# Two-layer graph attention, then eight-head attention, over 16 graphs

A Trainium2 kernel in raw Bass, and a series of changes to it. Each change is traced through the code, then its result is given.

Each of 16 graphs passes through two single-head layers (slots `"L"`) and then eight heads (slots `"H"`), with softmax over masked scores, residuals and layer norms; large products use fp16 high and low parts. `program` gives PE, ACT and DVE the same list of tiles: four prologue blocks, a loop of 14 bodies of 40 tiles, and a tail of 52. PE issues scores, transposes and the jobs of the tables, DVE masks scores and forms low parts, ACT exponentiates and copies, Pool finishes the layer norms, and SP issues most transfers. Three PSUM banks hold scores (`ps_s`), two hold transposed tiles (`ps_t`) and three hold job products (`ps_j`), whose last users `occupy` records. Counting semaphores order the engines, and each wait names the count that the needed instruction reaches.

## The inputs

The reference program's inputs, by name, type and shape:

~~~text
x: float32 [16, 512, 256]
adj: int32 [16, 512, 512]
L0_gnn_Wq: float32 [2, 128, 256]
L0_gnn_bq: float32 [2, 128]
L0_gnn_Wk: float32 [2, 128, 256]
L0_gnn_bk: float32 [2, 128]
L0_gnn_Wc: float32 [2, 256, 256]
L0_gnn_ln_g: float32 [2, 256]
L0_gnn_ln_b: float32 [2, 256]
L1_gnn_Wq: float32 [256, 256]
L1_gnn_bq: float32 [256]
L1_gnn_Wk: float32 [256, 256]
L1_gnn_bk: float32 [256]
L1_gnn_Wv: float32 [256, 256]
L1_gnn_bv: float32 [256]
L1_gnn_Wo: float32 [256, 256]
L1_gnn_bo: float32 [256]
L1_gnn_gamma: float32 [256]
L1_gnn_beta: float32 [256]
~~~

## The kernel

This version passes the check below. Parts that the changes do not touch are left out, as marked.

~~~python
from contextlib import ExitStack
import concourse.bass as bass
from concourse import mybir
P = 128
NB, N, D = 16, 512, 256
F = 128
H, HD = 8, 32
NT = N // P
DC = D // P
LN_EPS = 1e-5
L0_SCALE = float(F) ** -0.5 / 256
L1_SCALE = float(HD) ** -0.5 / 256
MASKED = -1e33
UP = 16.0
NONE_LEFT = 1e28
SUM_FLOOR = 0.5
LOOP_SLOTS = [("H", 3, "i"), ("H", 4, "i"), ("H", 5, "i"), ("L", 0, "i+2"), ("H", 6, "i"), ("H", 7, "i"),
              ("H", 0, "i+1"), ("H", 1, "i+1"), ("H", 2, "i+1"), ("L", 1, "i+2")]
LOOPS = NB - 2
LOOP_TILES = len(LOOP_SLOTS) * NT
TAIL_SLOTS = [("H", h, "i") for h in range(3, 8)] + [("H", h, "i+1") for h in range(8)]
AHEAD = 4
SBANKS = 3
LOOP_JOBS = [
    ("AV", (0, 1), "i+1", 1, (0, 0, 1, 1)),
    ("N", None, "i+1", 1, (3,)),
    ("M", None, "i+2", 0, (1,)),
    ("OG", (2, 0), "i", 0, (3, 5, 7)),
    ("R", None, "i", 0, (5,)),
    ("M", None, "i+2", 1, (5,)),
    ("QK", (1, 0), "i+2", 0, (4, 6)),
    ("XW", (2, 1), "i+2", 0, (8, 10)),
    ("QH", (0, 2), "i+1", 0, (12, 13)),
    ("AV", (1, 0), "i+2", 0, (14, 15, 16, 17)),
    ("QH", (2, 1), "i+1", 1, (18, 19)),
    ("N", None, "i+2", 0, (18,)),
    ("R", None, "i", 1, (22,)),
    ("OG", (0, 2), "i", 1, (22, 24, 26)),
    ("QK", (1, 2), "i+2", 1, (27, 28)),
    ("XW", (0, 1), "i+2", 1, (30, 31)),
    ("WO", (2, 0), "i", 0, (33, 34)),
    ("V", (1, 2), "i+1", 0, (36, 37)),
]
PRO_BLOCKS = [
    (3, [("L", 0, 0), ("L", 0, 1)], [("S", None, 0, 0), ("QK", (0, 1), 0, 0)],
     [("QK", (2, 0), 1, 0, (0, 0)), ("XW", (1, 2), 0, 0, (1, 1)), ("M", None, 1, 0, (0,)), ("M", None, 1, 1, (0,)),
      ("AV", (0, 1), 0, 0, (2, 3, 4, 5)), ("N", None, 0, 0, (5,)), ("B", (2, 0), 0, 0, (5,)),
      ("W", None, 0, 1, (6,)), ("XW", (1, 2), 1, 0, (6, 7)), ("AV", (0, 1), 1, 0, (7, 7, 7, 7)), ("N", None, 1, 0, (7,))]),
    (3, [("L", 1, 0)], [("QK", (2, 0), 0, 1)],
     [("XW", (1, 2), 0, 1, (0, 0)), ("W", None, 0, 2, (1,)), ("AV", (0, 1), 0, 1, (2, 3, 3, 3)), ("N", None, 0, 1, (3,))]),
    (3, [("L", 1, 1)], [("QK", (2, 0), 1, 1)],
     [("XW", (1, 2), 1, 1, (0, 0)), ("QH", (0, 1), 0, 0, (3, 3)), ("QH", (2, 0), 0, 1, (3, 3))]),
    (4, [("H", 0, 0), ("H", 1, 0), ("H", 2, 0)], [], [("V", (1, 2), 0, 0, (4, 6))]),
]
TAIL_JOBS = [
    ("AV", (0, 1), "i+1", 1, (0, 0, 1, 1)),
    ("R", None, "i", 0, (2,)),
    ("N", None, "i+1", 1, (3,)),
    ("OG", (2, 0), "i", 0, (3, 4, 6)),
    ("QH", (1, 2), "i+1", 0, (7, 8)),
    ("QH", (0, 1), "i+1", 1, (10, 11)),
    ("OG", (2, 0), "i", 1, (18, 20, 21)),
    ("R", None, "i", 1, (18,)),
    ("V", (1, 2), "i+1", 0, (22, 23)),
    ("WO", (0, 1), "i", 0, (25, 27)),
    ("R", None, "i+1", 0, (34,)),
    ("OG", (2, 0), "i+1", 0, (35, 37, 40)),
    ("R", None, "i+1", 1, (51,)),
    ("OG", (1, 2), "i+1", 1, (51, 51, 51)),
    ("WO", (0, 1), "i+1", 0, (51, 51)),
]
PRO_TILES = NT * sum(len(slots) for _, slots, _, _ in PRO_BLOCKS)
PARTS = {"AV": 4, "OG": 3, "R": 1, "N": 1, "S": 1, "B": 1, "W": 1, "M": 1}
DVE_TILES, LAST_DVE_TILES = (3,), (1, 3)
def graph_attention(nc, x, adj, l0, l1, out):
    fp32, fp16, bf16, i32 = mybir.dt.float32, mybir.dt.float16, mybir.dt.bfloat16, mybir.dt.int32
    ALU, ACT = mybir.AluOpType, mybir.ActivationFunctionType
# ... lines 78 to 81 left out
    with ctx:
        def sb(name, shape, dt=fp32):
            return ctx.enter_context(nc.sbuf_tensor(name, shape, dt))
        def sem(name):
            return ctx.enter_context(nc.semaphore(name))
# ... lines 87 to 138 left out
        r_wide = ot[:, 1].rearrange("p (t h d) -> p t h d", t=NT, h=4)
        stats = {s: sb(f"stats_{s}", [P, NT, 6]) for s in "LF"}
        moments = {s: sb(f"moments_{s}", [P, NT, 2]) for s in "LF"}
        minus_mean = {s: sb(f"minus_mean_{s}", [P, NT]) for s in "LF"}
        var_eps = {s: sb(f"var_eps_{s}", [P, NT]) for s in "LF"}
        rstd = {s: sb(f"rstd_{s}", [P, NT]) for s in "LF"}
        shift_wide = rb[:].rearrange("p (l c n) -> p l c n", l=2, c=DC)
        bo1 = ot[:, 1, 0:D]
        adj_spare = mask_h[:].rearrange("p t n -> p (t n)").bitcast(i32).rearrange("p (t n) -> p t n", t=2)
        raw_flat = pt_h[:].rearrange("p h t n -> p (h t n)")
        raw, at = {}, 0
        for name, width in (("wq0", 2 * DC * F), ("wk0", 2 * DC * F), ("wc0", 2 * DC * D),
                            ("wq1", DC * D), ("wk1", DC * D), ("wv1", DC * D)):
            raw[name] = raw_flat[:, at:at + width]
            at += width
        ps_s = [ctx.enter_context(nc.psum_tensor(f"ps_s{n}", [P, N], fp32)) for n in range(SBANKS)]
        ps_t = [ctx.enter_context(nc.psum_tensor(f"ps_t{n}", [P, NT, P], fp32)) for n in range(2)]
        ps_j = [ctx.enter_context(nc.psum_tensor(f"ps_j{n}", [P, N], fp32)) for n in range(3)]
        bounce = nc.dram_tensor("bounce", [DC, 4, HD, 4, N], fp16).ap()
        weights_in = sem("weights_in")
        ident_zero, ident_in, half_in = sem("ident_zero"), sem("ident_in"), sem("half_in")
        mean_in, bo_added, bx1_hi = sem("mean_in"), sem("bo_added"), sem("bx1_hi")
        pt_lo_ready, xw_hi = sem("pt_lo_ready"), sem("xw_hi")
        x_in, x1_in, adj_in = sem("x_in"), sem("x1_in"), sem("adj_in")
        mask0_ready, mask1_ready = sem("mask0_ready"), sem("mask1_ready")
        maskh_ready = [sem(f"maskh{r}_ready") for r in range(NT)]
        scores_done, masked, exps = sem("scores_done"), sem("masked"), sem("exps")
        transposed, copied_act, copied_dve = sem("transposed"), sem("copied_act"), sem("copied_dve")
        done = {j: sem(f"{j}_done") for j in
                ("QK", "AV", "XW", "Q", "K", "V", "O", "RB", "WO")}
        xs_hi, xs_ready, ys_hi, ys_ready = sem("xs_hi"), sem("xs_ready"), sem("ys_hi"), sem("ys_ready")
        xt_in, xt2_in = sem("xt_in"), sem("xt2_in")
        qk_hi, qk_ready, xw_ready, v_ready = sem("qk_hi"), sem("qk_ready"), sem("xw_ready"), sem("v_ready")
# ... lines 172 to 194 left out
        FIRST = 2
# ... lines 196 to 198 left out
        N_BIASES_IN = 3
        N_WEIGHTS_IN = 2 + 2 * 3
        def slots_before(i):
            return sum(len(slots) for _, slots, _, _ in PRO_BLOCKS) + len(LOOP_SLOTS) * i
        LAST_SLOTS = slots_before(LOOPS) + len(TAIL_SLOTS) - H
        def nth(b, l):
            if isinstance(b, int) and b + l == 1:
                return 2 if l else 1
            return 2 * b + l
        def l_buffer(b, l):
            return 1 if isinstance(b, int) and (b, l) == (1, 0) else l
        def q_and_k(b, l):
            if isinstance(b, int) and (b, l) == (1, 0):
                return xt2[:, 0], xt2[:, 1]
            return qt0[:], kt0[:]
        def by_dve(q, r):
            return r in (LAST_DVE_TILES if isinstance(q, int) and q >= LAST_SLOTS else DVE_TILES)
        def copied(q, r):
            mine = [t for t in range(NT) if by_dve(q, t) == by_dve(q, r)]
            before = q * (len(DVE_TILES) if by_dve(q, r) else NT - len(DVE_TILES))
            if isinstance(q, int) and q >= LAST_SLOTS:
                more = (q - LAST_SLOTS) * (len(LAST_DVE_TILES) - len(DVE_TILES))
                before += more if by_dve(q, r) else -more
            return copied_dve if by_dve(q, r) else copied_act, before + mine.index(r) + 1
        def scores_bank(pos):
            return pos % SBANKS if pos < LOOP_TILES - 1 else 1
        def scores_since(pos):
            return next(d for d in range(1, LOOP_TILES) if scores_bank((pos - d) % LOOP_TILES) == scores_bank(pos))
        def x_tile(b):
            return x2 if isinstance(b, int) and b == 1 else x0
        def x_loaded(b):
            if early(b, 2):
                return (x_in, 16) if b == 0 else (x1_in, 16)
            return x_in, 16 * b
        def early(count, n):
            return isinstance(count, int) and count < n
        def settle(eng):
            eng.sem_inc(waits_passed, 1)
        def program(walk, loop):
            q, last = 0, {}
            for n, (ahead, slots, pre, jobs) in enumerate(PRO_BLOCKS):
                after = ("H", 3, 0) if n == len(PRO_BLOCKS) - 1 else None
                b_ = block(q, slots, pre=pre, jobs=jobs, last=last, after=after, at=q * NT - PRO_TILES, ahead=ahead,
                           prev=PRO_BLOCKS[n - 1][1][-1] if n else None)
                walk(b_)
                q += len(slots)
                last = b_.in_bank
            from_prologue = last
            def named(rows, i):
                graph_of = {"i": i, "i+1": i + 1, "i+2": i + 2}
                return [tuple(graph_of.get(v, v) if isinstance(v, str) else v for v in row) for row in rows]
            def before_loop_body(i):
                return {bank: from_prologue.get(bank, ()) + occupants
                        for bank, occupants in block(0, (), jobs=named(LOOP_JOBS, i - 1)).in_bank.items()}
            with loop(0, LOOPS) as i:
                walk(block(slots_before(i), named(LOOP_SLOTS, i), jobs=named(LOOP_JOBS, i),
                           last=before_loop_body(i), before=True, after=("H", 3, i + 1), prev=("L", 1, i + 1)))
            i = LOOPS
            walk(block(slots_before(i), named(TAIL_SLOTS, i), jobs=named(TAIL_JOBS, i),
                       last=before_loop_body(i), before=True, prev=("L", 1, i + 1)))
        class block:
            def __init__(self, q0, slots, pre=(), jobs=(), last=(), before=False, after=None, at=0, ahead=AHEAD, prev=None):
                self.q0, self.slots, self.before, self.after, self.at = q0, slots, before, after, at
                self.n, self.ahead, self.prev = len(slots) * NT, ahead, prev
                self.in_bank = dict(last)
                self.pre, self.jobs = [], {}
                for name, banks, b, l in pre:
                    self.pre += [(name, banks, b, l, half, self.occupy(name, banks, b, l, half))
                                 for half in range(PARTS.get(name, 2))]
                ordered = sorted((k, n, half) for n, row in enumerate(jobs) for half, k in enumerate(row[4]))
                for k, n, half in ordered:
                    name, banks, b, l, _ = jobs[n]
                    self.jobs.setdefault(k, []).append(
                        (name, banks, b, l, half, self.occupy(name, banks, b, l, half)))
            def occupy(self, name, banks, b, l, half):
                if banks is None:
                    return ()
                if name == "B":
                    before = sum((self.in_bank.get(bank, ()) for bank in banks), ())
                    self.in_bank.update({bank: ((name, b, l, 0),) for bank in banks})
                    return before
                side = half // 2 if name in ("AV", "OG") else half
                before = self.in_bank.get(banks[side], ())
                self.in_bank[banks[side]] = ((name, b, l, side),)
                return before
            def tile(self, k):
                s, r = k // NT, k % NT
                if s < 0:
                    return None if self.prev is None else (self.q0 + s, r, *self.prev, None)
                pos = (self.at + k) % LOOP_TILES
                if s < len(self.slots):
                    return (self.q0 + s, r, *self.slots[s], pos)
                return None if self.after is None else (self.q0 + s, r, *self.after, pos)
            def tiles_at(self, k, ahead):
                first = not self.before and k == 0
                ks = range(0 if first else k + ahead, k + ahead + 1)
                return [t for t in map(self.tile, ks) if t is not None]
            def slot_of(self, kind, n, b):
                for s, (kind_, n_, b_) in enumerate(self.slots):
                    same_graph = b is b_ or (isinstance(b, int) and isinstance(b_, int) and b == b_)
                    if (kind_, n_) == (kind, n) and same_graph:
                        return self.q0 + s
                return self.q0 - 1
            def late_jobs(self, k):
                got = list(self.jobs.get(k - 1, ()))
                return got + (list(self.jobs.get(k, ())) if k >= self.n - 1 else [])
        PART_PAIRS = ((0, 0), (0, 1), (1, 0))
# ... lines 306 to 310 left out
        split_weights += [[
            (raw["wq1"], lambda a: wq1[:, a].rearrange("p c f -> p (c f)")),
            (raw["wk1"], lambda a: wk1[:, a].rearrange("p c f -> p (c f)")),
            (raw["wv1"], lambda a: wv1[:, a].rearrange("p c f -> p (c f)")),
        ]]
        blk = ctx.enter_context(nc.Block())
        @blk.sync
        def _(sp):
            def load_adj(b, h):
                if not early(b, 1):
                    sp.wait_ge(mask0_ready, 2 * b + h)
                    settle(sp)
                dst = adj_spare if early(b, 1) and h == 1 else adj_t[:]
                sp.dma_start(dst, adj_v[b][:, 2 * h:2 * h + 2]).then_inc(adj_in, 16)
            def load_raw(name, src, done_in):
                sp.dma_start(raw[name].rearrange("p (c e) -> p c e", c=DC),
                             src.rearrange("(c p) e -> p c e", p=P)).then_inc(done_in, 16)
            def load_layer(l, done_in):
                for name, src, width in (("wq0", l0["Wq"], F), ("wk0", l0["Wk"], F), ("wc0", l0["Wc"], D)):
                    sp.dma_start(raw[name][:, l * DC * width:(l + 1) * DC * width].rearrange("p (c f) -> p c f", c=DC),
                                 src[l].rearrange("(c p) f -> p c f", p=P)).then_inc(done_in, 16)
            def load_x(b):
                if not early(b, 2):
                    sp.wait_ge(y_ready["L"], 2 * nth(0 if early(b, 3) else b - 1, 0) + 2)
                    settle(sp)
                sp.dma_start(x_tile(b)[:], x_v[b]).then_inc(x_loaded(b)[0], 16)
            def turn_x(b, l):
                L = nth(b, l)
                if l == 0:
                    sp.wait_ge(xs_ready, b + 1)
                else:
                    sp.wait_ge(ys_ready, nth(b, 0) + 1)
                settle(sp)
                if early(b, 2) and l == 1:
                    sp.wait_ge(done["XW"], 2 * L)
                    settle(sp)
                elif not early(b, 2):
                    sp.wait_ge(done["XW"], 2 * (L - 1))
                    settle(sp)
                if not early(L, 1):
# ... lines 351 to 355 left out
            def turn_x2(b):
                sp.wait_ge(ys_ready, nth(b, 1) + 1)
                settle(sp)
                if not early(b, 1):
                    sp.wait_ge(done["V"], 2 * b)
                    settle(sp)
                    sp.wait_ge(done["K"], DC * b)
                    settle(sp)
                sp.dma_start_transpose(xt2[:].rearrange("p a c (t n) -> p (a c t) n", n=P),
                                       ys[:].rearrange("p a c t k -> p (a c t k)")).then_inc(xt2_in, 16)
            def copy_mask1(b):
                if not early(b, 1):
                    for r in range(NT):
                        sp.wait_ge(maskh_ready[r], 16 * b)
                        settle(sp)
                sp.wait_ge(mask0_ready, 2 * (b + 1))
                settle(sp)
                sp.dma_start(mask_a1[:], mask_a0[:]).then_inc(mask1_ready, 16)
            def copy_maskh(b, tiles, each, rows=range(NT)):
                for r in rows:
                    sp.wait_ge(masked, tiles + each * (r + 1))
                    settle(sp)
                    sp.wait_ge(mask1_ready, 16 * (b + 1))
                    settle(sp)
                    sp.dma_start(mask_h[:, r], mask_a1[:, r]).then_inc(maskh_ready[r], 16)
# ... lines 381 to 399 left out
            for dst, src in ((bq0, l0["bq"]), (bk0, l0["bk"])):
                sp.dma_start(dst[:], src).then_inc(biases0_in, 16)
            load_adj(0, 0)
            load_adj(0, 1)
            load_x(1)
            turn_x(0, 0)
            for dst, src in ((gain_c[:].rearrange("p l c -> p (l c)"), l0["g_c"]),
                             (shift_c[:].rearrange("p l c -> p (l c)"), l0["b_c"])):
                sp.dma_start(dst, src).then_inc(weights1_in, 16)
            load_layer(1, weights1_in)
            for name, src in (("wq1", l1["Wq"]), ("wk1", l1["Wk"]), ("wv1", l1["Wv"])):
                load_raw(name, src, weights1_in)
            turn_x(1, 0)
            for dst, src in ((bq1, l1["bq"]), (bk1, l1["bk"])):
                sp.dma_start(dst[:], src).then_inc(biases_in, 16)
            sp.dma_start(bv1[:], l1["bv"].partition_broadcast(P)).then_inc(biases_in, 16)
            copy_mask1(0)
# ... lines 417 to 426 left out
            turn_x(1, 1)
            sp.wait_ge(masked, 3 * NT)
            settle(sp)
            copy_mask1(1)
# ... lines 431 to 460 left out
            for t in range(NT):
                sp.wait_ge(last_rows, t + 1)
                sp.dma_start(out_v[NB - 1][:, t], y_f[:, t]).then_inc(last_stored, 16)
            sp.wait_ge(last_stored, 16 * NT)
        @blk.gpsimd
        def _(pool):
# ... lines 467 to 472 left out
            def rstd_of(s, c):
                pool.wait_ge(moments_ready[s], c + 1)
                pool.tensor_tensor(rstd[s][:], var_eps[s][:], minus_half[:], ALU.pow).then_inc(rstd_ready[s], 1)
            def gain_and_shift(s, c, y, norm, dst):
                g = gain[:, norm:norm + 1, :].to_broadcast([P, NT, D])
                h = shift[:, norm:norm + 1, :].to_broadcast([P, NT, D])
                pool.tensor_tensor(dst[:], y[:], g, ALU.mult).then_inc(gained[s], 1)
                pool.wait_ge(gained[s], c + 1)
                pool.tensor_tensor(dst[:], dst[:], h, ALU.add).then_inc(ln_done[s], 1)
            def split(src, dst, high, ready, n):
                src = src[:].rearrange("p t (c k) -> p c t k", c=DC)
                pool.tensor_copy(dst[:, 0], src).then_inc(high, 1)
                pool.wait_ge(high, n + 1)
                pool.tensor_tensor(dst[:, 1], src, dst[:, 0], ALU.subtract).then_inc(ready, 1)
            def split_x(b):
                pool.wait_ge(*x_loaded(b))
                settle(pool)
                if not early(b, 1):
                    pool.wait_ge(xt_in, 16 * (nth(b - 1, 0) + 1))
                    settle(pool)
                split(x_tile(b), xs, xs_hi, xs_ready, b)
            def split_y(b, l):
                rstd_of("L", nth(b, l))
                pool.wait_ge(normed["L"], nth(b, l) + 1)
                settle(pool)
                if l == 0 and early(b, 2):
                    if b == 1:
                        pool.wait_ge(xt_in, 16 * (nth(0, 1) + 1))
                        settle(pool)
                elif l == 1 and early(b, 1):
                    pool.wait_ge(xt_in, 16 * (nth(1, 1) + 1))
                    settle(pool)
                else:
                    pool.wait_ge(xt2_in, 16 * b)
                    settle(pool)
                    if l == 1:
                        pool.wait_ge(xt_in, 16 * (nth(b, 1) + 1))
                        settle(pool)
                split(y_l, ys, ys_hi, ys_ready, nth(b, l))
            def layer_norm_l0(b, l, dst):
                split_y(b, l)
                gain_and_shift("L", nth(b, l), y_l, l, dst)
            def residual(b):
                pool.wait_ge(ln_done["L"], 2 * NB if isinstance(b, int) and b == NB - 1 else 2 * b + 3)
                settle(pool)
                pool.tensor_copy(y_f[:], x2[:]).then_inc(xres_ready, 1)
            def finish(b):
                rstd_of("F", b)
                pool.wait_ge(rstd_ready["F"], b + 1)
                settle(pool)
                for t in range(NT):
                    last = pool.tensor_scalar(y_f[:, t], y_f[:, t], minus_mean["F"][:, t:t + 1],
                                              rstd["F"][:, t:t + 1], ALU.add, ALU.mult)
                last.then_inc(normed["F"], 1)
                pool.wait_ge(normed["F"], b + 1)
                gain_and_shift("F", b, y_f, 2, y_f)
                pool.wait_ge(ln_done["F"], b + 1)
                pool.dma_start(out_v[b], y_f[:]).then_inc(out_stored, 16)
                pool.wait_ge(out_stored, 16 * (b + 1))
# ... lines 532 to 540 left out
            split_x(2)
            pool.wait_ge(y_ready["L"], 2 * nth(0, 1) + 2)
            settle(pool)
            pool.wait_ge(gained["L"], nth(1, 0) + 1)
            pool.tensor_tensor(x1[:], y_f[:], shift[:, 0:1, :].to_broadcast([P, NT, D]), ALU.add)\
                .then_inc(ln_done["L"], 1)
            layer_norm_l0(0, 1, x2)
            with pool.Fori(0, LOOPS - 1) as i:
# ... lines 549 to 563 left out
        def _(pe):
            def bank(index, occupants):
                for name, b, l, half in occupants:
                    if name == "B":
                        pe.wait_ge(bias_ready, 1)
                    if name == "QK":
                        pe.wait_ge(qk_ready, 2 * nth(b, l) + half + 1)
                    if name == "XW":
                        pe.wait_ge(xw_ready, 2 * nth(b, l) + half + 1)
                    if name == "AV":
                        pe.wait_ge(y_ready["L"], 2 * nth(b, l) + half + 1)
                    if name == "QH":
                        pe.wait_ge(lo_ready["QK"[half]], DC * b + l + 1)
                    if name == "V":
                        pe.wait_ge(v_ready, 2 * b + half + 1)
# ... lines 579 to 582 left out
                return ps_j[index]
            def scores(q, r, kind, n, b, pos):
                n_tile = NT * q + r
                dst = ps_s[scores_bank(pos)][:]
                since = scores_since(pos)
                if not early(n_tile, since):
                    pe.wait_ge(masked, n_tile - since + 1)
                if kind == "L":
                    if r == 0:
                        pe.wait_ge(qk_ready, 2 * nth(b, n) + 2)
                    q_t, k_t = q_and_k(b, n)
                    for n_, (a, c) in enumerate(PART_PAIRS):
                        last = pe.matmul(dst, q_t[:, a, r * P:(r + 1) * P], k_t[:, c],
                                         start=n_ == 0, stop=n_ == 2)
                    last.then_inc(scores_done, 1)
                else:
                    if r == 0 and n % 4 == 0:
                        pe.wait_ge(stacked[n // 4], 16 * 8 * (b + 1))
                    pe.matmul(dst, stack[:, n, 0, r * P:(r + 1) * P], stack[:, n, 1, :],
                              start=True, stop=True).then_inc(scores_done, 1)
            def split_product(dst, lhs, rhs, chunks=DC, more=False):
                terms = [(a, c, e) for e in range(chunks) for a, c in PART_PAIRS]
                for n, (a, c, e) in enumerate(terms):
                    last = pe.matmul(dst, lhs(a, e), rhs(c, e), start=n == 0,
                                     stop=n == len(terms) - 1 and not more)
                return last
            def transposes(q, r, kind, n, b, pos, before_last):
                pe.wait_ge(exps, NT * q + r + 1)
                if before_last is not None and before_last[2] == "L":
                    r_, l, b_ = before_last[1], before_last[3], before_last[4]
                    pe.wait_ge(pt_lo_ready, NT * nth(b_, l) + r_ + 1)
                if not early(NT * q + r, 2):
                    pe.wait_ge(*(copied(q, r - 2) if r >= 2 else copied(q - 1, r + 2)))
                for t in range(NT):
                    last = pe.transpose(ps_t[r % 2][:, t], probs[:, r, t * P:(t + 1) * P], ident[:])
                last.then_inc(transposed, 1)
            def job(name, banks, b, l, half, before, blk_):
                L = nth(b, l)
                if name == "B":
                    wide, sums = (ps_j[bank][:] for bank in banks)
                    def shift_through(n, w, c0, shift_n):
                        for c in range(DC):
                            last = pe.matmul(sums[:, n:n + 1], w(c)[:, c0:c0 + P],
                                             shift_c[:, shift_n, c:c + 1], start=c == 0, stop=c == DC - 1)
                        return last
# ... lines 628 to 640 left out
                if name == "QK":
# ... lines 642 to 646 left out
                    last = split_product(out_bank[:], lambda a, c: w[:, a, l, c], lambda a, c: xt[:, l_buffer(b, l), a, c])
                    last.then_inc(done["QK"], 1)
                if name == "AV":
                    r = half
# ... lines 651 to 655 left out
                    last = split_product(out_bank[:, at:at + D], lambda a, t: pt_l[:, a, t, r * P:(r + 1) * P],
                                         lambda a, t: xw[:, a, t], NT)
                    last.then_inc(done["AV"], 1)
                if name == "XW":
                    pe.wait_ge(xt_in, 16 * (L + 1))
                    out_bank = bank(banks[half], before)
                    for t in range(2):
# ... lines 663 to 665 left out
                        if l == 1:
                            last = pe.matmul(out_bank[:, t * D:(t + 1) * D], mean_64[:], bx1[:],
                                             start=False, stop=True)
                    last.then_inc(done["XW"], 1)
                if name == "QH":
                    pe.wait_ge(xt2_in, 16 * (b + 1))
# ... lines 672 to 676 left out
                    last = split_product(out_bank[:], lambda a, c: w[:, a, c, l * P:(l + 1) * P],
                                         lambda a, c: xt2[:, a, c])
                    last.then_inc(done["QK"[half]], 1)
                if name == "V":
                    pe.wait_ge(xt2_in, 16 * (b + 1))
# ... lines 682 to 687 left out
                if name == "OG":
                    g, r = l, half
                    if r < 2:
                        for tile in range(2 * r, 2 * r + 2):
                            pe.wait_ge(*copied(blk_.slot_of("H", 4 * g + 3, b), tile))
                        if r == 0:
                            pe.wait_ge(v_ready, 2 * b + 2)
# ... lines 695 to 709 left out
                if name == "WO":
                    pe.wait_ge(ot_ready, FIRST + 2 * b + 2)
                    out_bank = bank(banks[half], before)
                    for t in range(2):
                        at = (2 * half + t) * P
                        for g in range(2):
                            last = pe.matmul(out_bank[:, t * D:(t + 1) * D], ot[:, g, at:at + P], wo1[:, g],
                                             start=g == 0, stop=g == 1)
                    last.then_inc(done["WO"], 1)
            def walk(b_):
                for j in b_.pre:
                    job(*j, b_)
                for k in range(b_.n):
                    ahead = b_.tiles_at(k, b_.ahead)
                    if k == 0 and not b_.before:
                        for t in ahead:
                            scores(*t)
                        ahead = []
                    transposes(*b_.tile(k), b_.tile(k - 2))
                    for t in ahead:
                        scores(*t)
                    for j in b_.jobs.get(k, ()):
                        job(*j, b_)
            pe.sem_inc(done["RB"], FIRST)
            pe.wait_ge(ident_in, 1)
            pe.wait_ge(mean_in, 1)
            program(walk, pe.Fori)
        @blk.scalar
        def _(act):
            def exp(q, r, kind, n, b, pos):
                tile = NT * q + r
                act.wait_ge(masked, tile + 1)
                if not early(tile, 4):
                    act.wait_ge(transposed, tile - 3)
                nm, total = (nm_l, sum_l) if kind == "L" else (nm_h, sum_h)
                n = l_buffer(b, n) if kind == "L" else n
                act.activation(probs[:, r], masked_s[:, r], ACT.Exp, bias=nm[:, n, r:r + 1], scale=-1.0,
                               accum_out=total[:, n, r:r + 1]).then_inc(exps, 1)
            def copy_tile(q, r, kind, n, b, pos):
                act.wait_ge(transposed, NT * q + r + 1)
                dst = (pt_l[:, 0] if kind == "L" else pt_h[:, n % 4])[:, :, r * P:(r + 1) * P]
                act.activation(dst, ps_t[r % 2][:], ACT.Copy).then_inc(copied_act, 1)
            def job(name, banks, b, l, half, before, blk_):
                L = nth(b, l)
                if name == "S":
                    act.wait_ge(weights0_in, 16 * N_WEIGHTS0_IN)
                    for full, part in split_weights[0]:
                        act.activation(part(0), full, ACT.Copy, scale=UP).then_inc(weights_hi, 1)
                    act.wait_ge(bias0_ready, 1)
                if name == "W":
                    act.wait_ge(scaled, l)
                    for full, part in split_weights[l]:
                        act.activation(part(0), full, ACT.Copy, scale=UP).then_inc(weights_hi, 1)
                    act.wait_ge(bias_ready, 1)
                if name == "R":
                    act.wait_ge(r_h_ready, 2 * b + l + 1)
                    act.wait_ge(done["RB"], FIRST + 2 * b + l)
                    act.activation(r_wide.rearrange("p t h d -> p h t d"),
                                   r_h[:].unsqueeze(3).to_broadcast([P, 4, NT, HD]), ACT.Copy)\
                        .then_inc(r_wide_ready, 1)
                if banks is None or name == "B":
                    return
                bank = ps_j[banks[half % 2]][:]
                if name == "QK":
                    act.wait_ge(done["QK"], 2 * L + half + 1)
                    dst, bias = q_and_k(b, l)[half], (bq0, bk0)[half]
                    act.activation(dst[:, 0], bank, ACT.Identity, bias=bias[:, l:l + 1]).then_inc(qk_hi, 1)
                if name == "XW":
                    act.wait_ge(done["XW"], 2 * L + half + 1)
                    act.activation(xw[:, 0, 2 * half:2 * half + 2].rearrange("p t e -> p (t e)"), bank, ACT.Copy,
                                   scale=1 / UP)\
                        .then_inc(xw_hi, 1)
                if name == "QH":
                    act.wait_ge(done["QK"[half]], DC * b + l + 1)
                    if not early(b, 1):
                        act.wait_ge(bounced[l], 16 * b)
                    bias = (bq1, bk1)[half]
                    act.activation(parts[:, l, 2 * half], bank, ACT.Identity, bias=bias[:, l:l + 1])\
                        .then_inc(hi_ready["QK"[half]], 1)
                if name == "OG" and half == 2:
                    g = l
                    act.wait_ge(done["RB"], FIRST + 2 * b + g + 1)
                    act.wait_ge(ot_ready, FIRST + 2 * b + g)
                    act.activation(rb[:], ps_j[banks[1]][:], ACT.Copy).then_inc(rb_ready, 1)
            def walk(b_):
                for j in b_.pre:
                    job(*j, b_)
                for k in range(b_.n):
                    for t in b_.tiles_at(k, b_.ahead - 2):
                        exp(*t)
                    copy_now(b_, k)
                    for j in b_.late_jobs(k):
                        job(*j, b_)
            def copy_now(b_, k):
                t = b_.tile(k)
                if not by_dve(*t[:2]):
                    copy_tile(*t)
# ... lines 807 to 809 left out
        def _(dve):
            def mask(q, r, kind, n, b, pos):
                tile = NT * q + r
                dve.wait_ge(scores_done, tile + 1)
                if not early(tile, 4):
                    dve.wait_ge(exps, tile - 3)
                if kind == "L":
                    if r == 0:
# ... lines 818 to 824 left out
                dve.tensor_tensor_reduce(out=masked_s[:, r], in0=ps_s[scores_bank(pos)][:], in1=m[:, r], scale=-scale,
                                         scalar=NONE_LEFT, op0=ALU.add, op1=ALU.min,
                                         accum_out=nm[:, n, r:r + 1]).then_inc(masked, 1)
            def copy_tile(q, r, kind, n, b, pos):
                dve.wait_ge(transposed, NT * q + r + 1)
                dst = (pt_l[:, 0] if kind == "L" else pt_h[:, n % 4])[:, :, r * P:(r + 1) * P]
                dve.tensor_copy(dst, ps_t[r % 2][:]).then_inc(copied_dve, 1)
            def low_tile(q, r, kind, n, b, pos):
                dve.wait_ge(transposed, NT * q + r + 1)
                dve.wait_ge(*copied(q, r))
                at = slice(r * P, (r + 1) * P)
                low_part(pt_l[:, 1, :, at], ps_t[r % 2][:], pt_l[:, 0, :, at], pt_lo_ready)
# ... lines 837 to 851 left out
            def low_part(dst, full, high, ready):
                dve.tensor_tensor(dst, full, high, ALU.subtract).then_inc(ready, 1)
            def low_weights(n):
                for m, (full, part) in enumerate(split_weights[n]):
                    dve.wait_ge(weights_hi, n * len(split_weights[n]) + m + 1)
                    last = dve.scalar_tensor_tensor(part(1), full, UP, part(0), ALU.mult, ALU.subtract)
                last.then_inc(weights_ready, 1)
            def make_mask(b, h):
                if h == 0 and not early(b, 1):
                    dve.wait_ge(mask1_ready, 16 * b)
                dve.wait_ge(adj_in, 32 if early(b, 1) else 16 * (2 * b + h + 1))
                settle(dve)
                src = adj_spare if early(b, 1) and h == 1 else adj_t[:]
                dve.tensor_scalar(mask_a0[:, 2 * h:2 * h + 2], src, 0.0, MASKED, ALU.is_equal,
                                  ALU.mult).then_inc(mask0_ready, 1)
            def job(name, banks, b, l, half, before, blk_):
                L = nth(b, l)
                if name == "S":
                    dve.wait_ge(biases0_in, 16 * N_BIASES0_IN)
                    dve.tensor_scalar(bq0[:, 0:1], bq0[:, 0:1], UP, None, ALU.mult)
                    dve.tensor_scalar(bk0[:, 0:1], bk0[:, 0:1], UP, None, ALU.mult).then_inc(bias0_ready, 1)
                    low_weights(0)
                    make_mask(0, 0)
# ... lines 875 to 914 left out
                if name == "R":
                    g = l
                    G = 2 * b + g
# ... lines 918 to 933 left out
                if name == "AV" and half % 2 == 1:
                    if half == 1:
                        dve.wait_ge(done["AV"], NT * L + 2)
                        dve.wait_ge(exps, NT * (blk_.slot_of("L", l, b) + 1))
                        dve.tensor_scalar(some_l[:], sum_l[:, l_buffer(b, l)], SUM_FLOOR, None, ALU.max).then_inc(some_ready, 1)
                        dve.wait_ge(some_ready, L + 1)
                        dve.reciprocal(r_l[:], some_l[:]).then_inc(r_l_ready, 1)
# ... lines 941 to 945 left out
                        else:
                            dve.wait_ge(ln_done["L"], nth(b, 0) + 1)
                    dve.wait_ge(done["AV"], NT * L + half + 1)
                    src = x1 if l else x_tile(b)
                    for t in range(2):
# ... lines 951 to 977 left out
            def walk(b_):
                for j in b_.pre:
                    job(*j, b_)
                for k in range(b_.n):
                    for t in b_.tiles_at(k, b_.ahead - 1):
                        mask(*t)
                    t = b_.tile(k)
                    if by_dve(*t[:2]):
                        copy_tile(*t)
                    if t[2] == "L":
                        low_tile(*t)
                    for j in b_.late_jobs(k):
                        job(*j, b_)
# ... lines 991 to 1003 left out
def kernel(**inputs):
# ... lines 1005 to 1010 left out
    def dram(name, a):
        a = _np.ascontiguousarray(a)
        arrays[name] = a
        return nc.dram_tensor(name, a.shape, _mybir.dt.from_np(a.dtype), kind="ExternalInput").ap()
    def arr(name):
        return _np.asarray(inputs[name])
# ... lines 1017 to 1041 left out
    out = nc.dram_tensor("out_dram", arrays["x_dram"].shape, _mybir.dt.float32, kind="ExternalOutput").ap()
# ... lines 1043 to 1046 left out
~~~

## The check

Each version is built for the chip and then run in the instruction-level simulator with its race detector on. The run must end, and the outputs must be finite and agree with the reference within bounds. A version can fail by a data race (a PSUM bank conflict among them), a semaphore race, a deadlock, NaN or inf, wrong values, a read of memory that it has not written, or a refusal by the build. The simulator fills memory that was never written with NaN and refuses most reads of bytes that still belong to an earlier tile.

## Change 1, to the kernel above

~~~diff
--- before.py
+++ after.py
@@ -42,15 +42,15 @@
     ("V", (1, 2), "i+1", 0, (36, 37)),
 ]
 PRO_BLOCKS = [
-    (3, [("L", 0, 0), ("L", 0, 1)], [("S", None, 0, 0), ("QK", (0, 1), 0, 0)],
-     [("QK", (2, 0), 1, 0, (0, 0)), ("XW", (1, 2), 0, 0, (1, 1)), ("M", None, 1, 0, (0,)), ("M", None, 1, 1, (0,)),
-      ("AV", (0, 1), 0, 0, (2, 3, 4, 5)), ("N", None, 0, 0, (5,)), ("B", (2, 0), 0, 0, (5,)),
-      ("W", None, 0, 1, (6,)), ("XW", (1, 2), 1, 0, (6, 7)), ("AV", (0, 1), 1, 0, (7, 7, 7, 7)), ("N", None, 1, 0, (7,))]),
-    (3, [("L", 1, 0)], [("QK", (2, 0), 0, 1)],
-     [("XW", (1, 2), 0, 1, (0, 0)), ("W", None, 0, 2, (1,)), ("AV", (0, 1), 0, 1, (2, 3, 3, 3)), ("N", None, 0, 1, (3,))]),
-    (3, [("L", 1, 1)], [("QK", (2, 0), 1, 1)],
-     [("XW", (1, 2), 1, 1, (0, 0)), ("QH", (0, 1), 0, 0, (3, 3)), ("QH", (2, 0), 0, 1, (3, 3))]),
-    (4, [("H", 0, 0), ("H", 1, 0), ("H", 2, 0)], [], [("V", (1, 2), 0, 0, (4, 6))]),
+    (3, [("L", 0, 0), ("L", 0, 1)], [("S", None, 0, 0), ("QK", (0, 1), 0, 0), ("XW", (2, 0), 0, 0)],
+     [("QK", (1, 2), 1, 0, (0, 0)), ("M", None, 1, 0, (0,)), ("M", None, 1, 1, (0,)),
+      ("AV", (0, 1), 0, 0, (2, 3, 3, 3)), ("N", None, 0, 0, (4,)), ("XW", (2, 0), 1, 0, (4, 5)),
+      ("B", (1, 2), 0, 0, (5,)), ("W", None, 0, 1, (5,)), ("AV", (0, 1), 1, 0, (6, 7, 7, 7)), ("N", None, 1, 0, (7,))]),
+    (3, [("L", 1, 0)], [("QK", (2, 0), 0, 1), ("XW", (1, 2), 0, 1)],
+     [("W", None, 0, 2, (1,)), ("AV", (0, 1), 0, 1, (2, 3, 3, 3)), ("N", None, 0, 1, (3,))]),
+    (3, [("L", 1, 1)], [("QK", (2, 0), 1, 1), ("XW", (1, 2), 1, 1)],
+     [("QH", (0, 1), 0, 0, (1, 1)), ("QH", (2, 0), 0, 1, (2, 3)), ("V", (1, 2), 0, 0, (3, 3))]),
+    (4, [("H", 0, 0), ("H", 1, 0), ("H", 2, 0)], [], []),
 ]
 TAIL_JOBS = [
     ("AV", (0, 1), "i+1", 1, (0, 0, 1, 1)),
~~~

The change reorders the prologue jobs in `PRO_BLOCKS`, moving three of the four `XW` jobs into the `pre` lists and `V` one block earlier, with new tiles and `ps_j` banks. Two things are to be checked: whether each `XW` rewrites `xw` only after the previous `AV` has read it, and whether `turn_x2(0)` can raise `xt2_in` for the `QH` job at `k` = 1 without work the engines issue only after it.

`AV` reads `xw` on PE, and ACT rewrites it behind `act.wait_ge(done["XW"], 2 * L + half + 1)`. In PE's order `XW` for L = 0 is a `pre` job, its four `AV` parts stand at k = 2, 3, 3, 3, `XW` for L = 1 at 4 and 5, and its `AV` at 6, 7, 7, 7. `XW` for L = 2 and L = 3 open the next two blocks, each behind all earlier `AV` parts. The Trainium skill (TensorE: Matmul & The Clock Gate) states that matmuls complete in program order, so each count of `done["XW"]` also says that the earlier `AV` has read `xw`.

For b = 0 `turn_x2` skips its `early` waits and needs `ys_ready` at 3. `split_y(0, 1)` supplies it once `normed["L"]` is 3, with `N` for (0, 1) in the block before, and once `xt_in` is 64, which `XW` in this block's `pre` has already awaited. SP's `masked` wait of 12 also ends with the block before. By the waits printed, `QH` at k = 1 therefore needs only work in front of it.

Verdict: it passes the check.

Result: the version passed the check.

## Change 2, on top of change 1

~~~diff
--- before.py
+++ after.py
@@ -145,6 +145,8 @@
         shift_wide = rb[:].rearrange("p (l c n) -> p l c n", l=2, c=DC)
         bo1 = ot[:, 1, 0:D]
         adj_spare = mask_h[:].rearrange("p t n -> p (t n)").bitcast(i32).rearrange("p (t n) -> p t n", t=2)
+        adj_next = stack[:].rearrange("p h a n -> p (h a n)").bitcast(i32)[:, 0:NT * N] \
+            .rearrange("p (t n) -> p t n", t=NT)
         raw_flat = pt_h[:].rearrange("p h t n -> p (h t n)")
         raw, at = {}, 0
         for name, width in (("wq0", 2 * DC * F), ("wk0", 2 * DC * F), ("wc0", 2 * DC * D),
@@ -159,7 +161,7 @@
         ident_zero, ident_in, half_in = sem("ident_zero"), sem("ident_in"), sem("half_in")
         mean_in, bo_added, bx1_hi = sem("mean_in"), sem("bo_added"), sem("bx1_hi")
         pt_lo_ready, xw_hi = sem("pt_lo_ready"), sem("xw_hi")
-        x_in, x1_in, adj_in = sem("x_in"), sem("x1_in"), sem("adj_in")
+        x_in, x1_in, adj_in, adj1_in = sem("x_in"), sem("x1_in"), sem("adj_in"), sem("adj1_in")
         mask0_ready, mask1_ready = sem("mask0_ready"), sem("mask1_ready")
         maskh_ready = [sem(f"maskh{r}_ready") for r in range(NT)]
         scores_done, masked, exps = sem("scores_done"), sem("masked"), sem("exps")
@@ -230,6 +232,14 @@
             if early(b, 2):
                 return (x_in, 16) if b == 0 else (x1_in, 16)
             return x_in, 16 * b
+        def adj_tile(b, h):
+            if early(b, 2):
+                return (adj_t[:], adj_spare)[h] if b == 0 else adj_next[:, 2 * h:2 * h + 2]
+            return adj_t[:]
+        def adj_loaded(b, h):
+            if early(b, 2):
+                return (adj_in, 32) if b == 0 else (adj1_in, 32)
+            return adj_in, 16 * (2 * b + h - 1)
         def early(count, n):
             return isinstance(count, int) and count < n
         def settle(eng):
@@ -317,11 +327,10 @@
         @blk.sync
         def _(sp):
             def load_adj(b, h):
-                if not early(b, 1):
+                if not early(b, 2):
                     sp.wait_ge(mask0_ready, 2 * b + h)
                     settle(sp)
-                dst = adj_spare if early(b, 1) and h == 1 else adj_t[:]
-                sp.dma_start(dst, adj_v[b][:, 2 * h:2 * h + 2]).then_inc(adj_in, 16)
+                sp.dma_start(adj_tile(b, h), adj_v[b][:, 2 * h:2 * h + 2]).then_inc(adj_loaded(b, h)[0], 16)
             def load_raw(name, src, done_in):
                 sp.dma_start(raw[name].rearrange("p (c e) -> p c e", c=DC),
                              src.rearrange("(c p) e -> p c e", p=P)).then_inc(done_in, 16)
@@ -859,10 +868,9 @@
             def make_mask(b, h):
                 if h == 0 and not early(b, 1):
                     dve.wait_ge(mask1_ready, 16 * b)
-                dve.wait_ge(adj_in, 32 if early(b, 1) else 16 * (2 * b + h + 1))
+                dve.wait_ge(*adj_loaded(b, h))
                 settle(dve)
-                src = adj_spare if early(b, 1) and h == 1 else adj_t[:]
-                dve.tensor_scalar(mask_a0[:, 2 * h:2 * h + 2], src, 0.0, MASKED, ALU.is_equal,
+                dve.tensor_scalar(mask_a0[:, 2 * h:2 * h + 2], adj_tile(b, h), 0.0, MASKED, ALU.is_equal,
                                   ALU.mult).then_inc(mask0_ready, 1)
             def job(name, banks, b, l, half, before, blk_):
                 L = nth(b, l)
~~~

The change loads graph 1's adjacency into `adj_next`, a view of `stack`, counted by a new semaphore `adj1_in`, and drops the `mask0_ready` wait from that load. Two things are to be checked: whether `make_mask(1, h)` writes `mask_a0` only after the `mask` tiles of graph 0 that read it have completed, and whether `adj_next` is read before the head data is written to `stack`.

In block 0 `ahead` is 3, so DVE issues `mask` for tiles 0, 1, 2 at k = 0 and for tile 3 at k = 1. Both `M` jobs of graph 1 follow in `late_jobs(1)`. `make_mask(1, 1)` writes `mask_a0[:, 2:4]`, the rows of tiles 2 and 3. `mask1_ready` at 16 comes from `copy_mask1(0)`, which asks only for `mask0_ready` 2. `adj1_in` at 32 counts two loads that `if not early(b, 2)` exempts; the second load used to need `mask0_ready` 3, raised by `make_mask(1, 0)` behind tile 3. `low_tile` of tile 1 waits for `copied_act` 2, and ACT's copy stands behind `exp` of tile 2, which needs `masked` 3. Tiles 0 to 2 are covered; the read of tile 3 is not.

Head data starts with `QH` in block 2, where PE's scores first wait for `masked` 13, a DVE instruction behind both `make_mask` calls. `adj_next` is read in time.

The Trainium skill (VectorE: DVE Perf Modes) says one intervening DVE instruction removes the same-engine read-after-write hazard that it measured. Here a write follows a read and several instructions intervene, so harm on a chip is unlikely, but the detector demands a semaphore.

Verdict: it fails with a data race.

Result: the version failed with a data race.

~~~text
RaceCondition: Single-core race (core 0)
WRITE(mask_a0) without proper synchronization with prior op READ(mask_a0) which is DVE instruction #20, but this WRITE is only synchronized with DVE instructions through #18.
Prior Instruction I-4217 : DVE TENSOR_TENSOR_REDUCE_ADD_MIN out=[dt.float32@masked_s_set+1536:[[2048, 128], [1, 512]], dt.float32@nm_l_set+3:[[8, 128], [1, 1]]] in=[dt.float32@ps_s0_set:[[512, 128], [1, 512]], dt.bfloat16@mask_a0_set+1536:[[2048, 128], [1, 512]], 10000000000000000000000000000, -0.00034526698300124393] isa_opcode=174 verify=True op_name=TENSOR_TENSOR_REDUCE_ADD_MIN rd1_en=True subdim=0 shape=CustomDveShape.TTSS imm2=0.0 row=1 perf_max=0 stateful=False 
[cut]
~~~

## Change 3, to the kernel above

~~~diff
--- before.py
+++ after.py
@@ -238,8 +238,7 @@
             q, last = 0, {}
             for n, (ahead, slots, pre, jobs) in enumerate(PRO_BLOCKS):
                 after = ("H", 3, 0) if n == len(PRO_BLOCKS) - 1 else None
-                b_ = block(q, slots, pre=pre, jobs=jobs, last=last, after=after, at=q * NT - PRO_TILES, ahead=ahead,
-                           prev=PRO_BLOCKS[n - 1][1][-1] if n else None)
+                b_ = block(q, slots, pre=pre, jobs=jobs, last=last, after=after, at=q * NT - PRO_TILES, ahead=ahead)
                 walk(b_)
                 q += len(slots)
                 last = b_.in_bank
@@ -252,14 +251,14 @@
                         for bank, occupants in block(0, (), jobs=named(LOOP_JOBS, i - 1)).in_bank.items()}
             with loop(0, LOOPS) as i:
                 walk(block(slots_before(i), named(LOOP_SLOTS, i), jobs=named(LOOP_JOBS, i),
-                           last=before_loop_body(i), before=True, after=("H", 3, i + 1), prev=("L", 1, i + 1)))
+                           last=before_loop_body(i), before=True, after=("H", 3, i + 1)))
             i = LOOPS
             walk(block(slots_before(i), named(TAIL_SLOTS, i), jobs=named(TAIL_JOBS, i),
-                       last=before_loop_body(i), before=True, prev=("L", 1, i + 1)))
+                       last=before_loop_body(i), before=True))
         class block:
-            def __init__(self, q0, slots, pre=(), jobs=(), last=(), before=False, after=None, at=0, ahead=AHEAD, prev=None):
+            def __init__(self, q0, slots, pre=(), jobs=(), last=(), before=False, after=None, at=0, ahead=AHEAD):
                 self.q0, self.slots, self.before, self.after, self.at = q0, slots, before, after, at
-                self.n, self.ahead, self.prev = len(slots) * NT, ahead, prev
+                self.n, self.ahead = len(slots) * NT, ahead
                 self.in_bank = dict(last)
                 self.pre, self.jobs = [], {}
                 for name, banks, b, l in pre:
@@ -283,8 +282,6 @@
                 return before
             def tile(self, k):
                 s, r = k // NT, k % NT
-                if s < 0:
-                    return None if self.prev is None else (self.q0 + s, r, *self.prev, None)
                 pos = (self.at + k) % LOOP_TILES
                 if s < len(self.slots):
                     return (self.q0 + s, r, *self.slots[s], pos)
@@ -513,7 +510,7 @@
                 split_y(b, l)
                 gain_and_shift("L", nth(b, l), y_l, l, dst)
             def residual(b):
-                pool.wait_ge(ln_done["L"], 2 * NB if isinstance(b, int) and b == NB - 1 else 2 * b + 3)
+                pool.wait_ge(ln_done["L"], nth(b, 1) + 1)
                 settle(pool)
                 pool.tensor_copy(y_f[:], x2[:]).then_inc(xres_ready, 1)
             def finish(b):
@@ -725,7 +722,7 @@
                         for t in ahead:
                             scores(*t)
                         ahead = []
-                    transposes(*b_.tile(k), b_.tile(k - 2))
+                    transposes(*b_.tile(k), b_.tile(k - 2) if k >= 2 else None)
                     for t in ahead:
                         scores(*t)
                     for j in b_.jobs.get(k, ()):
~~~

The change removes `prev` from `block`, passes `None` to `transposes` for a block's first two tiles, and makes `residual` wait for `nth(b, 1) + 1` on `ln_done["L"]`. Two things are to be checked: whether `low_tile` finishes reading `ps_t` for a preceding block's last `L` tiles before they are overwritten, and whether `residual` copies `x2` only after graph `b`'s layer 1 result is complete.

Every body and the tail start with r = 0 and r = 1, in the `ps_t` buffers of the preceding slot's r = 2 and r = 3. After a body that slot is `("L", 1, "i+2")`, and `low_tile` reports its reads through `pt_lo_ready`. With `None`, `transposes` waits for `exps` and `copied` only, so PE can overwrite `ps_t[0]` during DVE's read. This fault is real on a chip, but it needs a finished body, so the start of the second is its first occasion.

`layer_norm_l0(0, 1, x2)` stands just before `pool.Fori`; its add into `x2` is the third increment of `ln_done["L"]`, after (0, 0) and (1, 0). With the loop's `i` as `b`, `isinstance(b, int)` is false and `nth(b, 1)` is `2 * b + l`. On the first trip the threshold is 1 + 1 = 2, where `2 * b + 3` gave 3. Two is reached by the add into `x1`, so `pool.tensor_copy(y_f[:], x2[:])` is not ordered behind the add into `x2`. The Trainium skill (GPSIMD Engine Reference) states that completion does not hold back the next Pool instruction. This copy serves graph 0, within the first body, so it is met first.

Verdict: it fails with a data race.

Result: the version failed with a data race.

~~~text
RaceCondition: Single-core race (core 0)
READ(x2) without proper synchronization with prior op WRITE(x2) which is Pool instruction #31, but this READ is only synchronized with Pool instructions through #30.
Prior Instruction I-606 :  PL TensorTensor wait:S[gained_L]>=3 out=[dt.float32@x2_set:[[1024, 128], [1, 1024]]] in=[dt.float32@x2_set:[[1024, 128], [1, 1024]], dt.float32@shift_set+256:[[768, 128], [0, 4], [1, 256]]] op=AluOpType.add  update:S[ln_done_L]++1
Current Instruction I-618 :  PL TensorCopy out=[dt.float32@y_f_set:[[1024, 128], [1, 1024]]] in=[dt.float32@x2_set:[[1024, 128], [1, 1024]]]  update:S[xres_ready]++1
~~~

## Change 4, on top of change 1

~~~diff
--- before.py
+++ after.py
@@ -145,6 +145,8 @@
         shift_wide = rb[:].rearrange("p (l c n) -> p l c n", l=2, c=DC)
         bo1 = ot[:, 1, 0:D]
         adj_spare = mask_h[:].rearrange("p t n -> p (t n)").bitcast(i32).rearrange("p (t n) -> p t n", t=2)
+        adj_next = stack[:].rearrange("p h a n -> p (h a n)").bitcast(i32)[:, 0:NT * N] \
+            .rearrange("p (t n) -> p t n", t=NT)
         raw_flat = pt_h[:].rearrange("p h t n -> p (h t n)")
         raw, at = {}, 0
         for name, width in (("wq0", 2 * DC * F), ("wk0", 2 * DC * F), ("wc0", 2 * DC * D),
@@ -159,7 +161,7 @@
         ident_zero, ident_in, half_in = sem("ident_zero"), sem("ident_in"), sem("half_in")
         mean_in, bo_added, bx1_hi = sem("mean_in"), sem("bo_added"), sem("bx1_hi")
         pt_lo_ready, xw_hi = sem("pt_lo_ready"), sem("xw_hi")
-        x_in, x1_in, adj_in = sem("x_in"), sem("x1_in"), sem("adj_in")
+        x_in, x1_in, adj_in, adj1_in = sem("x_in"), sem("x1_in"), sem("adj_in"), sem("adj1_in")
         mask0_ready, mask1_ready = sem("mask0_ready"), sem("mask1_ready")
         maskh_ready = [sem(f"maskh{r}_ready") for r in range(NT)]
         scores_done, masked, exps = sem("scores_done"), sem("masked"), sem("exps")
@@ -230,6 +232,14 @@
             if early(b, 2):
                 return (x_in, 16) if b == 0 else (x1_in, 16)
             return x_in, 16 * b
+        def adj_tile(b, h):
+            if early(b, 2):
+                return (adj_t[:], adj_spare)[h] if b == 0 else adj_next[:, 2 * h:2 * h + 2]
+            return adj_t[:]
+        def adj_loaded(b, h):
+            if early(b, 2):
+                return (adj_in, 32) if b == 0 else (adj1_in, 32)
+            return adj_in, 16 * (2 * b + h - 1)
         def early(count, n):
             return isinstance(count, int) and count < n
         def settle(eng):
@@ -317,11 +327,10 @@
         @blk.sync
         def _(sp):
             def load_adj(b, h):
-                if not early(b, 1):
+                if not early(b, 2):
                     sp.wait_ge(mask0_ready, 2 * b + h)
                     settle(sp)
-                dst = adj_spare if early(b, 1) and h == 1 else adj_t[:]
-                sp.dma_start(dst, adj_v[b][:, 2 * h:2 * h + 2]).then_inc(adj_in, 16)
+                sp.dma_start(adj_tile(b, h), adj_v[b][:, 2 * h:2 * h + 2]).then_inc(adj_loaded(b, h)[0], 16)
             def load_raw(name, src, done_in):
                 sp.dma_start(raw[name].rearrange("p (c e) -> p c e", c=DC),
                              src.rearrange("(c p) e -> p c e", p=P)).then_inc(done_in, 16)
@@ -859,10 +868,11 @@
             def make_mask(b, h):
                 if h == 0 and not early(b, 1):
                     dve.wait_ge(mask1_ready, 16 * b)
-                dve.wait_ge(adj_in, 32 if early(b, 1) else 16 * (2 * b + h + 1))
+                if early(b, 2) and b == 1:
+                    dve.wait_ge(masked, NT)
+                dve.wait_ge(*adj_loaded(b, h))
                 settle(dve)
-                src = adj_spare if early(b, 1) and h == 1 else adj_t[:]
-                dve.tensor_scalar(mask_a0[:, 2 * h:2 * h + 2], src, 0.0, MASKED, ALU.is_equal,
+                dve.tensor_scalar(mask_a0[:, 2 * h:2 * h + 2], adj_tile(b, h), 0.0, MASKED, ALU.is_equal,
                                   ALU.mult).then_inc(mask0_ready, 1)
             def job(name, banks, b, l, half, before, blk_):
                 L = nth(b, l)
~~~

The change loads graph 1's adjacency into `adj_next`, a view of `stack`, counted by `adj1_in`, and makes `make_mask` for graph 1 wait for `masked` to reach `NT`. Two things are to be checked: whether the vector engine issues the first `NT` `mask` tiles before it reaches that wait, and whether `make_mask(1, h)` reads `adj_next` before the head data is written to `stack`.

In block 0 `ahead` is 3, and DVE calls `tiles_at(k, 2)`: `mask` for tiles 0, 1, 2 at k = 0 and for tile 3 at k = 1. The `M` jobs of graph 1 stand at k = 0 and run in `late_jobs(1)`, behind tile 3. PE issues all four scores before its first transposes, and `mask` skips the `exps` wait for tiles below 4. The four increments of `masked` therefore come from instructions already issued, and the wait for `NT` = 4 ends. It covers all four rows that graph 0's tiles read from `mask_a0`; `mask1_ready` at 16 covers the DMA of `copy_mask1(0)`.

`adj1_in` at 32 is the full count of two loads of 16, and neither load has a wait of its own for DVE. Head data begins with `QH` for graph 0 at k = 1 of block 2. In front of it PE issues that block's four scores, the last waiting for `masked` at 15 - 3 + 1 = 13. DVE issues that thirteenth `mask` behind both `make_mask` calls, and its queue is strict FIFO. Both reads of `adj_next` have thus completed before a `QH` product exists to be written to `stack`.

Verdict: it passes the check.

Result: the version passed the check.
